# A change to a kernel

A Trainium2 kernel in raw Bass. Each change is traced through the code before it is run; then its result is given, and at the end why.

## The inputs

The reference program's inputs, by name, type and shape:

~~~text
x: float32 [1354, 512]
adj: float32 [1354, 1354]
L0_gnn_weight: float32 [512, 512]
L0_gnn_bias: float32 [512]
L0_ffn_norm_w: float32 [512]
L0_ffn_w_macro: float32 [4, 512]
L0_ffn_w_micro: float32 [4, 2, 512]
L0_ffn_w1: float32 [8, 1024, 512]
L0_ffn_w2: float32 [8, 512, 1024]
~~~

## The kernel

This version passes the check below. Parts that the changes do not touch are left out, as marked.

~~~python
from contextlib import ExitStack
import concourse.bass as bass
from concourse import mybir
from concourse.alu_op_type import AluOpType as ALU
ACT = mybir.ActivationFunctionType
AX = mybir.AxisListType
F32 = mybir.dt.float32
F32R = mybir.dt.float32r
BF16 = mybir.dt.bfloat16
I32 = mybir.dt.int32
U32 = mybir.dt.uint32
P = 128
# ... lines 13 to 15 left out
LOOPS = 2
HALF = 512
def adj_ffn_program(nc, x, adj_t, gnn_w, gnn_b, norm_w, w_route, w1, w2, out):
    N, D = out.shape
    n_tiles = x.shape[0] // P
    last_rows = N - (n_tiles - 1) * P
    E, _, _, F = w1.shape
    G = w_route.shape[2] - E
    PICK = E // G
    KD = D // P
    KF = F // P
    HALVES = F // HALF
    CHUNKS = 2 * KD
    CW = F
    REGION = (n_tiles + 1) * P
    ROW = D + 1 + E
    GT = 4
# ... lines 33 to 40 stand in the diff
            return ctx.enter_context(nc.sbuf_tensor(name, shape, dt))
        def psum(name, shape):
            return ctx.enter_context(nc.psum_tensor(name, shape, F32))
        def sem(name):
            return ctx.enter_context(nc.semaphore(name))
        def dram(name, shape):
# ... lines 47 to 53 stand in the diff
        odd_area = weights[:, 1, :, :].rearrange("p a b -> p (a b)")
        sup = [even_area[:, h * n_tiles * D:(h + 1) * n_tiles * D] for h in range(2)]
        gw0 = 2 * n_tiles * D
        gw = [even_area[:, gw0 + h * KD * D:gw0 + (h + 1) * KD * D] for h in range(2)]
        adj = [[odd_area[:, (2 * b + h) * ADJ:(2 * b + h + 1) * ADJ] for h in range(2)] for b in range(2)]
        adj_raw = [raw[:, b * ADJ:(b + 1) * ADJ] for b in range(2)]
        XR = 4
# ... lines 61 to 66 stand in the diff
        zn = sb("zn", [P, 2, GT, ROW], F32)
        hidden = sb("hidden", [P, F], F32)
        xin = sb("xin", [P, ROW], F32)
        xT = [sb(f"xT_{h}", [P, KD * P], F32R) for h in ("hi", "lo")]
        hT = [sb(f"hT_{h}", [P, KF * P], F32R) for h in ("hi", "lo")]
        y_out = sb("y_out", [P, D], F32)
        y_row = sb("y_row", [P, 1], U32)
        zT = [y_out, sb("zT", [P, KD * P], F32)]
        w_norm = sb("w_norm", [P, D], F32)
        bias = xin[:, 0:D]
        ident = sb("ident", [P, P], F32)
        before = sb("before", [P, P], BF16)
        ones = sb("ones", [P, P], BF16)
        wr = sb("wr", [P, KD, G + E], F32)
        tok = sb("tok", [P, n_tiles + 1], F32)
# ... lines 82 to 86 left out
        eps_rms = sb("eps_rms", [P, 1], F32)
# ... lines 88 to 91 left out
        sumsq = sb("sumsq", [P, LOOPS * n_tiles], F32)
        rms = sb("rms", [P, LOOPS * n_tiles], F32)
        rrms = sb("rrms", [P, LOOPS * n_tiles], F32)
        lg = sb("lg", [P, GT, G + E], F32)
        gt_ = sb("gt", [P, GT, G, G], F32)
        eq_ = sb("eq", [P, GT, G, G], F32)
# ... lines 98 to 105 left out
        esum = sb("esum", [P, GT], F32)
        num = sb("num", [P, GT, G], F32)
        den = sb("den", [P, GT], F32)
        lv = sb("lv", [P, GT, G], F32)
# ... lines 110 to 116 stand in the diff
        n_f = sb("n_f", [1, E], F32)
# ... lines 118 to 122 left out
        pad_table = [sb(f"pad_table{L}", [1, E], I32) for L in range(LOOPS)]
# ... lines 124 to 126 left out
        ht_ps = psum("ht_ps", [P, 2, HALF])
# ... lines 128 to 150 stand in the diff
        s_step = sem("vector_steps")
# ... lines 152 to 163 left out
        s_adjl = sem("adj_lo_made")
# ... lines 165 to 170 stand in the diff
        s_znT = sem("zn_turned")
        s_zT = sem("zT_copied")
        s_lg = sem("logits_made")
        s_lgt = sem("logits_taken")
# ... lines 175 to 178 left out
        s_slot = sem("slots_made")
        s_table = sem("tables_made")
        s_padt = sem("pad_tile_made")
        s_wh = sem("weight_hi_made")
        s_wl = sem("weight_lo_made")
# ... lines 184 to 194 left out
        s_y = sem("y_summed")
# ... lines 196 to 202 stand in the diff
        def w2_part(par, h, kf):
            c0 = KD * CW + kf * D
            return weights[:, par, h, c0:c0 + D]
# ... lines 206 to 209 left out
        def table_value(eng, L, e):
            cell = tile_table[L][0:1, e:e + 1] if isinstance(e, int) else tile_table[L][0:1, bass.ds(e, 1)]
            least = (e if isinstance(e, int) else 1) + E * L
            return eng.value_load(cell, min_val=least, max_val=4 * n_tiles * LOOPS)
        def experts(eng, L, tile):
# ... lines 215 to 227 left out
            start = table_value(eng, L, E - 3)
# ... lines 229 to 244 stand in the diff
        @block.sync
        def _(sp):
            def load_x(i):
                if i >= XR:
                    sp.wait_ge(s_xn, i - XR + 1)
                sp.dma_start(x_raw[i % XR], x[i * P:(i + 1) * P, :]).then_inc(s_x[i % XR], 16)
# ... lines 251 to 254 left out
            def load_residual(i):
                b = i % 2
# ... lines 257 to 264 stand in the diff
                if i == 0:
                    sp.dma_start(gw_raw.rearrange("p (k n) -> p k n", k=KD),
# ... lines 267 to 269 left out
            sp.dma_start(bias, gnn_b.partition_broadcast(P)).then_inc(s_const, 16)
            sp.dma_start(w_norm[:], norm_w.partition_broadcast(P)).then_inc(s_const, 16)
            sp.dma_start(wr[:], w_route.rearrange("k p n -> p k n")).then_inc(s_const, 16)
            for i in range(XR, n_tiles):
                load_x(i)
            load_residual(0)
            load_residual(1)
# ... lines 277 to 335 stand in the diff
            pool.iota(tok_i, [[P, n_tiles + 1]], base=0, channel_multiplier=1)
# ... lines 337 to 364 stand in the diff
            def split_hi(dst, src, ready):
                act.copy(dst, src).then_inc(ready, 1)
            def std_of(i):
                act.wait_ge(s_var, i + 1)
                act.activation(std[:, i:i + 1], mv[:, i, 1:2], ACT.Sqrt, bias=eps_ln[:, 0:1]).then_inc(s_std, 1)
            def adj_hi(i):
                act.wait_ge(s_adj[i % 2], 16 * (i // 2 + 1))
# ... lines 372 to 383 stand in the diff
                    act.wait_ge(s_lg, n - 1)
                act.copy(zT[n % 2][:], turn_ps[n % 2][:]).then_inc(s_zT, 1)
            def exps(Q, nt):
                act.wait_ge(s_exi, Q + 1)
                act.activation(ex[:, 0:nt, :], ex_in[:, 0:nt, :], ACT.Exp).then_inc(s_exo, 1)
            def load_chunk(en, c):
                w, k = (w1, c) if c < KD else (w2, c - KD)
                src = w[en, k] if isinstance(en, int) else w[bass.ds(en, 1), k, :, :].rearrange("a p n -> p (a n)")
                act.dma_start(raw_chunk(c), src).then_inc(s_raw[c], 16)
# ... lines 393 to 403 stand in the diff
                    if j >= 2:
                        act.wait_ge(s_sup, j - 1)
                    split_hi(hT[0][:, j % 2 * D:(j % 2 + 1) * D], turn_ps[j % 2][:], s_xnh)
# ... lines 407 to 430 stand in the diff
                act.wait_ge(s_raw[c], 16)
                split_hi(chunk(0, 0, c), raw_chunk(c), s_wh)
                act.wait_ge(s_wl, c + 1)
# ... lines 434 to 451 stand in the diff
                    split_hi(xT[0][:], xt_ps[:], s_xh)
                def tile(g, e, par, first, prev, start):
                    more = first and not (L == LOOPS - 1 and isinstance(e, int) and e == E - 1)
                    load = first and not (L == LOOPS - 1 and isinstance(e, int) and e >= E - 2)
                    en = e + E * L
                    def next_hi(c):
                        act.wait_ge(s_raw[c], 16 * (en + 2) if isinstance(en, int) else en * 16 + 32)
# ... lines 459 to 467 left out
                    for half in range(HALVES):
                        act.wait_ge(s_h, g * HALVES + (half + 1))
# ... lines 470 to 476 left out
                    if load:
                        for c in range(KD):
                            act.wait_ge(s_wl, en * CHUNKS + (CHUNKS + c + 1))
                            load_chunk((e + 2) % E if isinstance(e, int) else e + 2, c)
                    for half in range(HALVES):
                        act.wait_ge(s_ht, g * HALVES + (half + 1))
                        split_hi(hT[0][:, half * HALF:(half + 1) * HALF], ht_ps[:, half, :], s_hh)
                    if more:
# ... lines 485 to 493 stand in the diff
        def _(pe):
            def turn(dst, src, kd0, n, ready):
                for k in range(n):
                    m = pe.transpose(dst[:, k * P:(k + 1) * P], src[:, (kd0 + k) * P:(kd0 + k + 1) * P], ident[:])
                m.then_inc(ready, 1)
            def product(dst, pairs, ready):
                for k, ((ah, al), (bh, bl)) in enumerate(pairs):
                    pe.matmul(dst, ah, bh, start=(k == 0), stop=False)
# ... lines 502 to 517 stand in the diff
                m.then_inc(s_lg, 1)
            def ranks(Q, nt):
                pe.wait_ge(s_mask, Q + 1)
                pe.matmul(rk_ps[:, 0:(nt + 1) * E], before[:], mask[:, 0:nt + 1, :].rearrange("p t e -> p (t e)"),
                          start=True, stop=True)
                for t in range(nt):
# ... lines 524 to 528 left out
            for i in range(n_tiles + 1):
# ... lines 530 to 534 left out
                if i >= 1:
# ... lines 536 to 541 left out
                    c0 = j % 2 * D
# ... lines 543 to 546 left out
            for i in range(n_tiles + 4):
                if i < n_tiles:
                    pe.wait_ge(s_adjl, i + 1)
                    if i >= 2:
                        pe.wait_ge(s_x1, i - 1)
                    product(h_ps[:, i % 2, :],
                            [([adj[i % 2][h][:, j * P:(j + 1) * P] for h in range(2)],
                              [sup[h][:, j * D:(j + 1) * D] for h in range(2)]) for j in range(n_tiles)], s_conv)
# ... lines 555 to 574 stand in the diff
                    pe.wait_ge(s_xin, g * 16 + 16 * (L + 1))
                    turn(xt_ps, xin, 0, KD, s_xt)
                def y_product(nxt, par, chunks):
                    pe.wait_ge(s_wl, chunks)
                    pe.wait_ge(s_yt, nxt)
                    for half in range(HALVES):
                        pe.wait_ge(s_hl, nxt * HALVES + (half + 1))
# ... lines 582 to 587 left out
                def tile(g, e, par, first, prev, start):
                    en = e + E * L
                    if first:
                        pe.wait_ge(s_wl, en * CHUNKS + KD)
# ... lines 592 to 599 left out
                    for half in range(HALVES):
                        pe.wait_ge(s_silu, g * HALVES + (half + 1))
                        turn(ht_ps[:, half, :], hidden, half * KD, KD, s_ht)
                turn_x(table_value(pe, L, 0))
                ended = experts(pe, L, tile)
                y_product(ended, (E - 1) % 2, E * (L + 1) * CHUNKS)
        @block.vector
        def _(dve):
            steps = [0]
            def step(ins):
                steps[0] += 1
                ins.then_inc(s_step, 1)
                dve.wait_ge(s_step, steps[0])
            def lo(dst, src, hi, ready):
                dve.tensor_tensor(dst, src, hi.bitcast(F32), ALU.subtract).then_inc(ready, 1)
            def moments(i, src):
                step(dve.bn_stats(stats[:, i, :], src))
                dve.bn_aggr(mv[:, i, :], stats[:, i, :]).then_inc(s_var, 1)
            def normalise(i, dst, src, ready):
                dve.wait_ge(s_std, i + 1)
                step(dve.reciprocal(rstd[:, i:i + 1], std[:, i:i + 1]))
                dve.tensor_scalar(dst, src, mv[:, i, 0:1], rstd[:, i:i + 1], ALU.subtract,
                                  ALU.mult).then_inc(ready, 1)
# ... lines 623 to 642 stand in the diff
                u = lg[:, t_, G:].rearrange("p t (g k) -> p t g k", k=PICK)
                step(dve.tensor_reduce(top[:, t_], macro, AX.X, ALU.max))
                step(dve.tensor_tensor(d1[:, t_, :], u[:, :, :, 0], u[:, :, :, 1], ALU.subtract))
# ... lines 646 to 657 stand in the diff
                step(dve.tensor_tensor(flat_g(gt_), flat_g(gt_), flat_g(eq_), ALU.add))
                step(dve.tensor_reduce(rank[:, t_, :], gt_[:, t_, :, :], AX.X, ALU.add))
                dve.tensor_tensor(pick[:, t_, :, 0], u[:, :, :, 0], u[:, :, :, 1], ALU.is_ge)
                step(dve.tensor_tensor(pick[:, t_, :, 1], u[:, :, :, 0], u[:, :, :, 1], ALU.is_lt))
                for s in range(2):
                    ins = dve.scalar_tensor_tensor(
                        out=chosen[s][:, t_, :].rearrange("p t (g k) -> p (t g) k", k=PICK),
                        in0=bc(rank[:, t_, :].rearrange("p t g -> p (t g)").unsqueeze(2), [P, nt * G, PICK]),
                        scalar=float(s), in1=pick[:, t_, :, :].rearrange("p t g k -> p (t g) k"),
                        op0=ALU.is_equal, op1=ALU.mult)
                step(ins)
                dve.memset(mask[:, nt, :], 0.0)
                full = nt - 1 if tiles[-1] == n_tiles - 1 else nt
                ins = dve.tensor_tensor(mask[:, 0:full, :], chosen[0][:, 0:full, :], chosen[1][:, 0:full, :], ALU.add)
                if full < nt:
                    step(dve.tensor_tensor(placed[0][:, full, :], chosen[0][:, full, :], chosen[1][:, full, :],
                                           ALU.add))
                    ins = dve.tensor_scalar(mask[:, full, :], placed[0][:, full, :], valid[:, 0:1], None, ALU.mult)
# ... lines 676 to 682 stand in the diff
                step(dve.scalar_tensor_tensor(out=num[:, t_, :], in0=rank[:, t_, :], scalar=2.0, in1=ex[:, t_, 0:G],
                                              op0=ALU.is_lt, op1=ALU.mult))
                step(dve.tensor_reduce(den[:, t_], num[:, t_, :], AX.X, ALU.add))
                step(dve.scalar_tensor_tensor(out=den[:, t_], in0=esum[:, t_], scalar=EPS, in1=den[:, t_],
                                              op0=ALU.mult, op1=ALU.add))
                step(dve.reciprocal(den[:, t_], den[:, t_]))
                step(dve.tensor_scalar(lv[:, t_, :], ex[:, t_, G:], EPS, 1.0 + EPS, ALU.mult, ALU.add))
                step(dve.reciprocal(lv[:, t_, :], lv[:, t_, :]))
                step(dve.tensor_tensor(num[:, t_, :], num[:, t_, :], bc(den[:, t_].unsqueeze(2), [P, nt, G]),
# ... lines 692 to 700 stand in the diff
                    ins = dve.tensor_tensor(placed[s][:, t_, :], place[:, t_, :], chosen[s][:, t_, :], ALU.mult)
                step(ins)
                for s in range(2):
# ... lines 704 to 710 stand in the diff
                step(dve.tensor_scalar(n_i[:], n_f[:], float(P - 1), None, ALU.add))
                step(dve.tensor_scalar(n_t[:], n_i[:], P.bit_length() - 1, None, ALU.logical_shift_right))
                step(dve.tensor_scalar(pre[0][:, 4:], n_t[:], 1.0, None, ALU.max))
                for k in range(3):
                    step(dve.tensor_tensor(pre[k + 1][:, 4:], pre[k][:, 4:], pre[k][:, 4 - 2 ** k:4 + E - 2 ** k],
                                           ALU.add))
                dve.tensor_copy(tile_table[L][:, 0:1], tiles_before[:])
# ... lines 718 to 725 stand in the diff
            for k in range(4):
# ... lines 727 to 739 left out
            dve.nop().then_inc(s_yt, 1)
# ... lines 741 to 749 stand in the diff
                if i < n_tiles:
# ... lines 751 to 753 left out
                if i >= 1:
# ... lines 755 to 757 left out
                    lo(hT[1][:, c], turn_ps[j % 2][:], hT[0][:, c], s_xnl)
                    if j >= 1:
# ... lines 760 to 795 stand in the diff
                lo(chunk(1, par, c), raw_chunk(c), chunk(0, par, c), s_wl)
# ... lines 797 to 816 stand in the diff
                        weight_lo(0, c, 0)
# ... lines 818 to 823 left out
                def take_y(nxt):
# ... lines 825 to 827 left out
                    dve.tensor_scalar(y_out[:], y_ps[:], meta_y[:, 1:2], None, ALU.mult).then_inc(s_yt, 1)
                def tile(g, e, par, first, prev, start):
# ... lines 830 to 847 left out
                    for half in range(HALVES):
                        c = slice(half * HALF, (half + 1) * HALF)
                        dve.wait_ge(s_hh, g * HALVES + (half + 1))
# ... lines 851 to 856 left out
                dve.wait_ge(s_meta, first_tile + (L + 1))
# ... lines 858 to 868 stand in the diff
    from concourse.bass_utils import run_bass_kernel_spmd
    x, adj, w1, w2 = (np.asarray(a) for a in (x, adj, L0_ffn_w1, L0_ffn_w2))
    N, D = x.shape
    E, F, _ = w1.shape
# ... lines 873 to 892 left out
~~~

## The check

Each version is built for the chip and then run in the instruction-level simulator with its race detector on. The run must end, and the outputs must be finite and agree with the reference within bounds. A version can fail by a data race, a semaphore race, a deadlock, NaN or inf, wrong values, a read of memory that it has not written, or a refusal by the build. The simulator fills memory that was never written with NaN and refuses most reads of bytes that still belong to an earlier tile.

## Change 1, to the kernel above

~~~diff
--- before.py
+++ after.py
@@ -33,8 +33,7 @@
     groups = [list(range(a, min(a + GT, n_tiles))) for a in range(0, n_tiles, GT)]
     NQ = len(groups)
     ADJ = n_tiles * P
-    FLAT = N * D // P
-    PIECE = FLAT // 4
+    assert NQ == 3 and len(groups[-1]) * ROW <= 2 * F
     N_LN = 2 * n_tiles
     with ExitStack() as ctx:
         def sb(name, shape, dt):
@@ -47,7 +46,7 @@
             return nc.dram_tensor(name, shape, F32, kind="Internal").ap()
         regions = dram("regions", (E * REGION, ROW))
         z_rows = dram("z_rows", (n_tiles * P + P, D))
-        x1_rows = dram("x1_rows", (n_tiles * P, D))
+        sum_rows = dram("sum_rows", (n_tiles * P + P, D))
         weights = sb("weights", [P, 2, 2, CHUNKS * CW], F32R)
         raw = sb("raw", [P, CHUNKS * CW], F32)
         even_area = weights[:, 0, :, :].rearrange("p a b -> p (a b)")
@@ -61,6 +60,9 @@
         x_raw = [raw[:, 2 * ADJ + b * D:2 * ADJ + (b + 1) * D] for b in range(XR)]
         gw_raw = raw[:, 2 * ADJ + XR * D:2 * ADJ + (XR + KD) * D]
         col0 = 2 * ADJ + (XR + KD) * D
+        z_buf = [raw[:, CHUNKS * CW - (2 - b) * D:CHUNKS * CW - (1 - b) * D] for b in range(2)]
+        LATE = CHUNKS - 2
+        raw_rows = raw[:, LATE * CW:]
         diff = raw[:, col0:col0 + P].bitcast(I32)
         tok_i = raw[:, col0 + P:col0 + P + n_tiles + 1].bitcast(I32)
         base_i = raw[:, col0 + 2 * P:col0 + 2 * P + E].bitcast(I32)
@@ -110,7 +112,7 @@
         place = sb("place", [P, GT, E], F32)
         placed = [sb(f"placed{s}", [P, GT, E], F32) for s in range(2)]
         slot_f = sb("slot_f", [P, 2, GT], F32)
-        slots = [sb(f"slots{b}", [P, 2, GT], U32) for b in range(2)]
+        slots = [sb(f"slots{q}", [P, 2, GT], U32) for q in range(NQ)]
         meta_next = sb("meta_next", [P, 1 + E], F32)
         meta_tile = sb("meta_tile", [P, 1 + E], F32)
         meta_y = sb("meta_y", [P, 2], F32)
@@ -128,23 +130,23 @@
         lg_ps = psum("lg_ps", [P, HALF])
         rk_ps = psum("rk_ps", [P, HALF])
         turn_ps = [xt_ps, y_ps]
+        LG = GT * (G + E)
         rk = rk_ps[:, 0:(GT + 1) * E].rearrange("p (t e) -> p t e", e=E)
         s_gw = sem("gw_loaded")
         s_const = sem("const_loaded")
         s_x = [sem(f"x_loaded{b}") for b in range(XR)]
         s_adj = [sem(f"adj_loaded{b}") for b in range(2)]
         s_res = [sem(f"residual_loaded{b}") for b in range(2)]
-        s_x1st = [sem(f"x1_stored{b}") for b in range(2)]
+        s_sumst = [sem(f"sum_stored{b}") for b in range(2)]
         s_zst = [sem(f"z_stored{b}") for b in range(2)]
-        s_zin = [sem(f"z_loaded{b}") for b in range(2 * GT)]
+        s_zin = [sem(f"z_loaded{i}") for i in range(n_tiles)]
         s_padz = sem("pad_rows_cleared")
         s_pad = sem("pads_filled")
-        s_disp = [sem(f"dispatched{b}") for b in range(2)]
+        s_disp = [sem(f"dispatched{q}") for q in range(NQ)]
         s_xin = sem("xin_loaded")
         s_raw = [sem(f"chunk_loaded{c}") for c in range(CHUNKS)]
-        s_added = sem("y_added")
-        s_fx = sem("x1_reloaded")
-        s_fz = [sem(f"z_reloaded{k}") for k in range(4)]
+        s_zadd = sem("y_added_to_z")
+        s_sumadd = sem("y_added_to_sum")
         s_out = sem("out_stored")
         s_iota = sem("iotas_made")
         s_made = sem("constants_made")
@@ -165,6 +167,7 @@
         s_conv = sem("convolution_summed")
         s_x1 = sem("x1_made")
         s_z = sem("z_made")
+        s_sum = sem("x1_plus_z_made")
         s_ss = sem("squares_summed")
         s_rms = sem("rms_made")
         s_zn = sem("zn_made")
@@ -196,7 +199,6 @@
         s_yt = sem("y_taken")
         s_begun = sem("y_adding")
         s_yf = sem("y_out_free")
-        s_final = sem("final_added")
         def w1_part(par, h, kd, half):
             c0 = kd * CW + half * HALF
             return weights[:, par, h, c0:c0 + HALF]
@@ -229,16 +231,12 @@
             for e in range(E - 3, E):
                 start = one(e, e % 2, start, True)
             return start
-        def dispatched(b, below):
-            return sum(2 * 16 * len(groups[q % NQ]) for q in range(below) if q % 2 == b)
-        def z_loads(Q, t):
-            return sum(q % 2 == Q % 2 and t < len(groups[q % NQ]) for q in range(NQ, Q + 1))
-        def flat(rows):
-            return rows.rearrange("r c -> (r c)").rearrange("(p f) -> p f", p=P)
-        def z_flat(k):
-            if k < 2:
-                return raw[:, FLAT + k * PIECE:FLAT + (k + 1) * PIECE]
-            return zn[:].rearrange("p a t c -> p (a t c)")[:, (k - 2) * PIECE:(k - 1) * PIECE]
+        def rows_buffer(L, q, t, c0=0, c1=ROW):
+            if q < 2 or L == 0:
+                return zn[:, q % 2, t, c0:c1]
+            return raw_rows[:, t * ROW + c0:t * ROW + c1]
+        def dispatched(q, L):
+            return 2 * 16 * len(groups[q]) * (L + 1)
         def rows_of(t):
             return last_rows if t == n_tiles - 1 else P
         block = ctx.enter_context(nc.Block())
@@ -257,8 +255,7 @@
                 if i < 2:
                     sp.wait_ge(s_xnT, n_tiles)
                 else:
-                    sp.wait_ge(s_x1st[b], 16 * (i // 2))
-                    sp.wait_ge(s_z, i - 1)
+                    sp.wait_ge(s_sumst[b], 16 * (i // 2))
                 sp.dma_start(hidden[:, b * D:(b + 1) * D], x[i * P:(i + 1) * P, :]).then_inc(s_res[b], 16)
             for i in range(XR):
                 load_x(i)
@@ -277,59 +274,59 @@
             for i in range(n_tiles):
                 if i + 2 < n_tiles:
                     load_adj(i + 2)
-                sp.wait_ge(s_x1, i + 1)
-                sp.dma_start(x1_rows[i * P:(i + 1) * P, :], hidden[:, i % 2 * D:(i % 2 + 1) * D]
-                             ).then_inc(s_x1st[i % 2], 16)
                 sp.wait_ge(s_z, i + 1)
-                sp.dma_start(z_rows[i * P:(i + 1) * P, :], zn[:, i // GT % 2, i % GT, 0:D]
-                             ).then_inc(s_zst[i % 2], 16)
+                sp.dma_start(z_rows[i * P:(i + 1) * P, :], z_buf[i % 2]).then_inc(s_zst[i % 2], 16)
+                sp.wait_ge(s_sum, i + 1)
+                sp.dma_start(sum_rows[i * P:(i + 1) * P, :], hidden[:, i % 2 * D:(i % 2 + 1) * D]
+                             ).then_inc(s_sumst[i % 2], 16)
                 if i + 2 < n_tiles:
                     load_residual(i + 2)
             for L in range(LOOPS):
                 if L > 0:
-                    sp.wait_ge(s_added, ended * 16)
+                    sp.wait_ge(s_zadd, ended * 16)
                     for q, tiles in enumerate(groups):
-                        Q = NQ * L + q
+                        if q == 2:
+                            sp.wait_ge(s_wl, (E * L + 1) * CHUNKS)
                         for t, i in enumerate(tiles):
-                            if t == 0:
-                                sp.wait_ge(s_disp[Q % 2], dispatched(Q % 2, Q))
-                            sp.dma_start(zn[:, Q % 2, t, 0:D], z_rows[i * P:(i + 1) * P, :]
-                                         ).then_inc(s_zin[Q % 2 * GT + t], 16)
+                            sp.dma_start(rows_buffer(L, q, t, 0, D), z_rows[i * P:(i + 1) * P, :]
+                                         ).then_inc(s_zin[i], 16)
                 sp.wait_ge(s_padt, L + 1)
                 if L == 0:
-                    sp.dma_start(z_rows[n_tiles * P:, :], hidden[:, 0:D]).then_inc(s_padz, 16)
+                    for rows in (z_rows, sum_rows):
+                        sp.dma_start(rows[n_tiles * P:, :], zn[:, 1, 0, 0:D]).then_inc(s_padz, 16)
+                def fill_pads(e):
+                    cell = pad_table[L][0:1, e:e + 1] if isinstance(e, int) else pad_table[L][0:1, bass.ds(e, 1)]
+                    first_pad = sp.value_load(cell, min_val=0, max_val=(E - 1) * REGION + N)
+                    sp.dma_start(regions[bass.ds(first_pad, P), :], zn[:, 1, 0, :]).then_inc(s_pad, 16)
                 sp.wait_ge(s_table, L + 1)
-                for e in range(E):
-                    first_pad = sp.value_load(pad_table[L][0:1, e:e + 1], min_val=0, max_val=(E - 1) * REGION + N)
-                    sp.dma_start(regions[bass.ds(first_pad, P), :], hidden[:, 0:ROW]).then_inc(s_pad, 16)
-                sp.wait_ge(s_pad, 16 * E * (L + 1))
-                sp.wait_ge(s_padz, 16)
-                for b in range(2):
-                    sp.wait_ge(s_disp[b], dispatched(b, NQ * (L + 1)))
+                fill_pads(0)
+                sp.wait_ge(s_padz, 32)
+                for q in range(NQ):
+                    sp.wait_ge(s_disp[q], dispatched(q, L))
                 def load_tile(g, e, par, first, prev, start):
                     if prev or L > 0:
                         sp.wait_ge(s_xt, g + L)
                         sp.wait_ge(s_meta, g + L)
+                    if first:
+                        sp.wait_ge(s_pad, e * 16 + 16 * (E * L + 1))
                     row = e * REGION if first else e * REGION + (g - start) * P
                     if not isinstance(row, int):
                         row = nc.s_assert_within(row, 0, (E - 1) * REGION + ADJ, skip_runtime_bounds_check_because=
                                                  "g is one of the expert's tiles, of which there are at most n_tiles")
                     src = regions[row:row + P, :] if isinstance(row, int) else regions[bass.ds(row, P), :]
                     sp.dma_start(xin[:], src).then_inc(s_xin, 16)
+                    if first and not (isinstance(e, int) and e == E - 1):
+                        fill_pads(e + 1)
                 ended = experts(sp, L, load_tile)
                 load_tile(ended, E - 1, 1, True, True, ended)
-            sp.wait_ge(s_wl, LOOPS * E * CHUNKS)
-            sp.dma_start(raw[:, 0:FLAT], flat(x1_rows[0:N, :])).then_inc(s_fx, 16)
-            sp.wait_ge(s_added, ended * 16)
-            for k in range(4):
-                sp.dma_start(z_flat(k), flat(z_rows[0:N, :])[:, k * PIECE:(k + 1) * PIECE]).then_inc(s_fz[k], 16)
-            for k in range(4):
-                sp.wait_ge(s_final, k + 1)
-                sp.dma_start(flat(out)[:, k * PIECE:(k + 1) * PIECE], raw[:, k * PIECE:(k + 1) * PIECE]
+            sp.wait_ge(s_sumadd, ended * 16)
+            for k in range(2):
+                sp.dma_start(out[k * N // 2:(k + 1) * N // 2, :], sum_rows[k * N // 2:(k + 1) * N // 2, :]
                              ).then_inc(s_out, 16)
-            sp.wait_ge(s_x1st[0], 16 * ((n_tiles + 1) // 2))
-            sp.wait_ge(s_x1st[1], 16 * (n_tiles // 2))
-            sp.wait_ge(s_out, 64)
+            for b in range(2):
+                sp.wait_ge(s_zst[b], 16 * ((n_tiles + 1 - b) // 2))
+                sp.wait_ge(s_sumst[b], 16 * ((n_tiles + 1 - b) // 2))
+            sp.wait_ge(s_out, 32)
         @block.gpsimd
         def _(pool):
             pool.iota(diff, [[1, P]], base=0, channel_multiplier=-1)
@@ -337,28 +334,32 @@
             pool.iota(base_i, [[REGION, E]], base=0, channel_multiplier=0).then_inc(s_iota, 1)
             for L in range(LOOPS):
                 for q, tiles in enumerate(groups):
-                    Q = NQ * L + q
-                    pool.wait_ge(s_slot, Q + 1)
+                    pool.wait_ge(s_slot, NQ * L + q + 1)
                     for t, i in enumerate(tiles):
                         n = rows_of(i)
                         for s in range(2):
                             pool.indirect_dma_start(
-                                regions, bass.IndirectOffsetOnAxis(ap=slots[Q % 2][0:n, s, t:t + 1], axis=0),
-                                zn[0:n, Q % 2, t, :], None).then_inc(s_disp[Q % 2], 16)
+                                regions, bass.IndirectOffsetOnAxis(ap=slots[q][0:n, s, t:t + 1], axis=0),
+                                rows_buffer(L, q, t)[0:n, :], None).then_inc(s_disp[q], 16)
                 if L == 0:
-                    pool.wait_ge(s_padz, 16)
+                    pool.wait_ge(s_padz, 32)
                     for b in range(2):
                         pool.wait_ge(s_zst[b], 16 * ((n_tiles + 1 - b) // 2))
+                        pool.wait_ge(s_sumst[b], 16 * ((n_tiles + 1 - b) // 2))
                 pool.wait_ge(s_table, L + 1)
                 first_tile = table_value(pool, L, 0)
                 ended = table_value(pool, L, E)
+                last = L + 1 == LOOPS
                 with pool.Fori(first_tile, ended) as g:
                     pool.wait_ge(s_yt, g + 2)
                     pool.sem_inc(s_begun)
-                    pool.indirect_dma_start(
-                        z_rows, bass.IndirectOffsetOnAxis(ap=y_row[:, 0:1], axis=0),
-                        y_out[:], None, compute_op=ALU.add).then_inc(s_added, 16)
-                    pool.wait_ge(s_added, g * 16 + 16)
+                    for rows, added in [(sum_rows, s_sumadd)] if last else [(z_rows, s_zadd), (sum_rows, s_sumadd)]:
+                        pool.indirect_dma_start(
+                            rows, bass.IndirectOffsetOnAxis(ap=y_row[:, 0:1], axis=0),
+                            y_out[:], None, compute_op=ALU.add).then_inc(added, 16)
+                    if not last:
+                        pool.wait_ge(s_zadd, g * 16 + 16)
+                    pool.wait_ge(s_sumadd, g * 16 + 16)
                     pool.nop().then_inc(s_yf, 1)
         @block.scalar
         def _(act):
@@ -372,12 +373,14 @@
                 if i >= 2:
                     act.wait_ge(s_conv, i - 1)
                 split_hi(adj[i % 2][0], adj_raw[i % 2], s_adjh)
-            def rms_of(n, buf, t):
-                act.activation(ht_ps[:, 0, :], zn[:, buf, t, 0:D], ACT.Square,
-                               accum_out=sumsq[:, n:n + 1]).then_inc(s_ss, 1)
-                act.wait_ge(s_ss, n + 1)
-                act.activation(rms[:, n:n + 1], sumsq[:, n:n + 1], ACT.Sqrt, scale=1.0 / D,
-                               bias=eps_rms[:, 0:1]).then_inc(s_rms, 1)
+            def square(n, src):
+                if n >= 2:
+                    act.wait_ge(s_ss, n - 1)
+                act.activation(ht_ps[:, n % 2, :], src, ACT.Square, accum_out=sumsq[:, n:n + 1]).then_inc(s_ss, 1)
+            def root(n, count):
+                act.wait_ge(s_ss, n + count)
+                act.activation(rms[:, n:n + count], sumsq[:, n:n + count], ACT.Sqrt, scale=1.0 / D,
+                               bias=eps_rms[:, 0:1]).then_inc(s_rms, count)
             def copy_zT(n):
                 act.wait_ge(s_znT, n + 1)
                 if n >= 2:
@@ -393,11 +396,10 @@
             act.wait_ge(s_gw, 16)
             split_hi(gw[0], gw_raw, s_gwh)
             act.wait_ge(s_made, 1)
+            std_of(0)
             for i in range(n_tiles + 1):
-                if i < n_tiles:
-                    std_of(i)
-                if i in (2, 4):
-                    adj_hi(i // 2 - 1)
+                if i + 1 < n_tiles:
+                    std_of(i + 1)
                 if i >= 1:
                     j = i - 1
                     act.wait_ge(s_xnT, j + 1)
@@ -407,24 +409,32 @@
                     if j >= 1:
                         act.wait_ge(s_sup, j)
                         split_hi(sup[0][:, (j - 1) * D:j * D], h_ps[:, (j - 1) % 2, :], s_suph)
+                if i in (3, 6):
+                    adj_hi(i // 3 - 1)
             act.wait_ge(s_sup, n_tiles)
             split_hi(sup[0][:, (n_tiles - 1) * D:], h_ps[:, (n_tiles - 1) % 2, :], s_suph)
             for i in range(n_tiles + 4):
-                if i >= 1 and i + 1 < n_tiles:
-                    adj_hi(i + 1)
+                if i + 2 < n_tiles:
+                    adj_hi(i + 2)
                 if i < n_tiles:
                     std_of(n_tiles + i)
-                if i == n_tiles - 1:
+                if i == n_tiles - 2:
                     act.wait_ge(s_adjl, n_tiles)
-                    for c in range(CHUNKS):
+                    for c in range(CHUNKS - 1):
                         load_chunk(0, c)
-                if 2 <= i < n_tiles + 2:
-                    copy_zT(i - 2)
+                if i == n_tiles:
+                    act.wait_ge(s_sum, n_tiles)
+                    for b in range(2):
+                        act.wait_ge(s_zst[b], 16 * ((n_tiles + 1 - b) // 2))
+                    load_chunk(0, CHUNKS - 1)
+                if 1 <= i < n_tiles + 1:
+                    copy_zT(i - 1)
                 if i < n_tiles:
                     act.wait_ge(s_z, i + 1)
-                    rms_of(i, i // GT % 2, i % GT)
+                    square(i, z_buf[i % 2])
+                    root(i, 1)
                 for q, tiles in enumerate(groups):
-                    if i == tiles[-1] + 4:
+                    if i == tiles[-1] + 2:
                         exps(q, len(tiles))
             act.wait_ge(s_conv, n_tiles)
             for c in range(CHUNKS):
@@ -434,18 +444,25 @@
                 load_chunk(1, c)
             for L in range(LOOPS):
                 if L > 0:
-                    for i in range(n_tiles + 4):
-                        n = n_tiles * L + i
-                        if 1 <= i < n_tiles + 1:
-                            copy_zT(n - 1)
-                        if i < n_tiles:
-                            Q = NQ * L + i // GT
-                            k = Q % 2 * GT + i % GT
-                            act.wait_ge(s_zin[k], 16 * z_loads(Q, i % GT))
-                            rms_of(n, Q % 2, i % GT)
-                        for q, tiles in enumerate(groups):
-                            if i == tiles[-1] + 4:
-                                exps(NQ * L + q, len(tiles))
+                    n0 = n_tiles * L
+                    for q, tiles in enumerate(groups):
+                        for t, i in enumerate(tiles):
+                            act.wait_ge(s_zin[i], 16 * L)
+                            square(n0 + i, rows_buffer(L, q, t, 0, D))
+                            if i >= GT:
+                                copy_zT(n0 + i - GT)
+                        root(n0 + tiles[0], len(tiles))
+                    waiting = list(range(NQ))
+                    for i in range(n_tiles - GT, n_tiles):
+                        while groups[waiting[0]][-1] + 2 <= i:
+                            q = waiting.pop(0)
+                            exps(NQ * L + q, len(groups[q]))
+                        copy_zT(n0 + i)
+                    for q in waiting:
+                        exps(NQ * L + q, len(groups[q]))
+                    act.wait_ge(s_disp[2], dispatched(2, L))
+                    for c in range(LATE, CHUNKS):
+                        load_chunk(1, c)
                 act.wait_ge(s_table, L + 1)
                 def x_hi(g):
                     act.wait_ge(s_xt, g + (L + 1))
@@ -485,9 +502,12 @@
                         for c in range(KD, CHUNKS):
                             next_hi(c)
                     if load:
-                        for c in range(KD, CHUNKS):
+                        for c in range(KD, LATE if isinstance(e, int) and e == E - 1 else CHUNKS):
                             act.wait_ge(s_wl, en * CHUNKS + (CHUNKS + c + 1))
                             load_chunk((e + 2) % E if isinstance(e, int) else e + 2, c)
+                if L == 0:
+                    for b in range(2):
+                        act.wait_ge(s_sumst[b], 16 * ((n_tiles + 1 - b) // 2))
                 x_hi(table_value(act, L, 0))
                 experts(act, L, tile)
         @block.tensor
@@ -502,16 +522,16 @@
                     pe.matmul(dst, ah, bl, start=False, stop=False)
                     m = pe.matmul(dst, al, bh, start=False, stop=(k == len(pairs) - 1))
                 m.then_inc(ready, 1)
-            def turn_zn(n, buf, t):
+            def turn_zn(n, q, t):
                 pe.wait_ge(s_zn, n + 1)
                 if n >= 2:
                     pe.wait_ge(s_zT, n - 1)
-                turn(turn_ps[n % 2], zn[:, buf, t, :], 0, KD, s_znT)
+                turn(turn_ps[n % 2], rows_buffer(n // n_tiles, q, t), 0, KD, s_znT)
             def logits(n, Q, t):
                 pe.wait_ge(s_zT, n + 1)
-                if t == 0 and Q > 0:
-                    pe.wait_ge(s_lgt, Q)
-                c0 = t * (G + E)
+                if t == 0 and Q > 1:
+                    pe.wait_ge(s_lgt, Q - 1)
+                c0 = Q % 2 * LG + t * (G + E)
                 for k in range(KD):
                     m = pe.matmul(lg_ps[:, c0:c0 + G + E], zT[n % 2][:, k * P:(k + 1) * P], wr[:, k, :],
                                   start=(k == 0), stop=(k == KD - 1))
@@ -555,20 +575,20 @@
                 if 2 <= i < n_tiles + 2:
                     logits(i - 2, (i - 2) // GT, (i - 2) % GT)
                 if 1 <= i < n_tiles + 1:
-                    turn_zn(i - 1, (i - 1) // GT % 2, (i - 1) % GT)
+                    turn_zn(i - 1, (i - 1) // GT, (i - 1) % GT)
                 for q, tiles in enumerate(groups):
-                    if i == tiles[-1] + 4:
+                    if i == tiles[-1] + 3:
                         ranks(q, len(tiles))
             for L in range(LOOPS):
                 if L > 0:
                     for i in range(n_tiles + 4):
                         n = n_tiles * L + i
                         if i < n_tiles:
-                            turn_zn(n, (NQ * L + i // GT) % 2, i % GT)
+                            turn_zn(n, i // GT, i % GT)
                         if 1 <= i < n_tiles + 1:
                             logits(n - 1, NQ * L + (i - 1) // GT, (i - 1) % GT)
                         for q, tiles in enumerate(groups):
-                            if i == tiles[-1] + 4:
+                            if i == tiles[-1] + 3:
                                 ranks(NQ * L + q, len(tiles))
                 pe.wait_ge(s_table, L + 1)
                 def turn_x(g):
@@ -623,20 +643,19 @@
             def adj_lo(i):
                 dve.wait_ge(s_adjh, i + 1)
                 lo(adj[i % 2][1], adj_raw[i % 2], adj[i % 2][0], s_adjl)
-            def make_zn(n, buf, t):
-                dve.wait_ge(s_rms, n + 1)
-                step(dve.reciprocal(rrms[:, n:n + 1], rms[:, n:n + 1]))
-                z = zn[:, buf, t, 0:D]
-                dve.scalar_tensor_tensor(out=z, in0=z, scalar=rrms[:, n:n + 1], in1=w_norm[:], op0=ALU.mult,
+            def make_zn(n, dst, src):
+                dve.scalar_tensor_tensor(out=dst, in0=src, scalar=rrms[:, n:n + 1], in1=w_norm[:], op0=ALU.mult,
                                          op1=ALU.mult).then_inc(s_zn, 1)
+            def rrms_of(n, count):
+                dve.wait_ge(s_rms, n + count)
+                step(dve.reciprocal(rrms[:, n:n + count], rms[:, n:n + count]))
             def bc(ap, shape):
                 return ap.broadcast_to(shape)
             def route_a(Q, tiles):
                 nt = len(tiles)
-                buf = Q % 2
                 t_ = slice(0, nt)
                 dve.wait_ge(s_lg, n_tiles * (Q // NQ) + tiles[-1] + 1)
-                dve.tensor_copy(lg[:, t_, :].rearrange("p t e -> p (t e)"), lg_ps[:, 0:nt * (G + E)]
+                dve.tensor_copy(lg[:, t_, :].rearrange("p t e -> p (t e)"), lg_ps[:, Q % 2 * LG:Q % 2 * LG + nt * (G + E)]
                                 ).then_inc(s_lgt, 1)
                 dve.wait_ge(s_lgt, Q + 1)
                 macro = lg[:, t_, 0:G]
@@ -646,12 +665,10 @@
                 dve.tensor_tensor(ex_in[:, t_, 0:G], macro, bc(top[:, t_].unsqueeze(2), [P, nt, G]), ALU.subtract)
                 dve.scalar_tensor_tensor(out=ex_in[:, t_, G:], in0=d1[:, t_, :], scalar=-1.0, in1=d1[:, t_, :],
                                          op0=ALU.mult, op1=ALU.min).then_inc(s_exi, 1)
-                for t in range(nt):
-                    other = bc(lg[:, t, 0:G].unsqueeze(1), [P, G, G])
-                    own = bc(lg[:, t, 0:G].unsqueeze(2), [P, G, G])
-                    dve.tensor_tensor(gt_[:, t, :, :], other, own, ALU.is_gt)
-                    ins = dve.tensor_tensor(eq_[:, t, :, :], other, own, ALU.is_equal)
-                step(ins)
+                other = bc(macro.unsqueeze(2), [P, nt, G, G])
+                own = bc(macro.unsqueeze(3), [P, nt, G, G])
+                dve.tensor_tensor(gt_[:, t_, :, :], other, own, ALU.is_gt)
+                step(dve.tensor_tensor(eq_[:, t_, :, :], other, own, ALU.is_equal))
                 flat_g = lambda a: a[:, t_, :, :].rearrange("p t g k -> p t (g k)")
                 low = bc(lower[:].rearrange("p g k -> p (g k)").unsqueeze(1), [P, nt, G * G])
                 step(dve.tensor_tensor(flat_g(eq_), flat_g(eq_), low, ALU.mult))
@@ -676,7 +693,7 @@
                 ins.then_inc(s_mask, 1)
             def route_b(Q, tiles):
                 nt = len(tiles)
-                buf = Q % 2
+                L, q = divmod(Q, NQ)
                 t_ = slice(0, nt)
                 dve.wait_ge(s_exo, Q + 1)
                 step(dve.tensor_reduce(esum[:, t_], ex[:, t_, 0:G], AX.X, ALU.add))
@@ -692,9 +709,9 @@
                                        ALU.mult))
                 step(dve.tensor_tensor(num[:, t_, :], num[:, t_, :], lv[:, t_, :], ALU.mult))
                 for t, i in enumerate(tiles):
-                    dve.tensor_tensor(zn[:, buf, t, D + 1:].rearrange("p (g k) -> p g k", k=PICK),
+                    dve.tensor_tensor(rows_buffer(L, q, t, D + 1).rearrange("p (g k) -> p g k", k=PICK),
                                       bc(num[:, t, :].unsqueeze(2), [P, G, PICK]), pick[:, t, :, :], ALU.mult)
-                dve.tensor_copy(zn[:, buf, t_, D:D + 1].rearrange("p t a -> p (t a)"), tok[:, tiles[0]:tiles[-1] + 1])
+                    dve.tensor_copy(rows_buffer(L, q, t, D, D + 1), tok[:, i:i + 1])
                 dve.wait_ge(s_rank, Q + 1)
                 step(dve.tensor_tensor(place[:, t_, :], rk[:, t_, :], bc(base[:].unsqueeze(1), [P, nt, E]), ALU.add))
                 for s in range(2):
@@ -704,7 +721,7 @@
                     ins = dve.tensor_reduce(slot_f[:, s, t_], placed[s][:, t_, :], AX.X, ALU.add)
                 step(ins)
                 step(dve.tensor_tensor(base[:], base[:], rk[:, nt, :], ALU.add))
-                dve.tensor_copy(slots[buf][:, :, t_], slot_f[:, :, t_]).then_inc(s_slot, 1)
+                dve.tensor_copy(slots[q][:, :, t_], slot_f[:, :, t_]).then_inc(s_slot, 1)
             def tables(L):
                 step(dve.tensor_copy(pad_table[L][:], base[0:1, :]))
                 step(dve.tensor_tensor(n_f[:], base[0:1, :], base0[0:1, :], ALU.subtract))
@@ -718,8 +735,9 @@
                 step(dve.tensor_scalar(tile_table[L][:, 1:], pre[3][:, 4:], tiles_before[:, 0:1], None, ALU.add))
                 dve.tensor_tensor(tiles_before[:], tiles_before[:], pre[3][:, 3 + E:], ALU.add).then_inc(s_table, 1)
             def pad_tile(L):
-                step(dve.memset(hidden[:, 0:ROW], 0.0))
-                dve.tensor_copy(hidden[:, D:D + 1], tok[:, n_tiles:n_tiles + 1]).then_inc(s_padt, 1)
+                dve.wait_ge(s_disp[1], dispatched(1, L))
+                step(dve.memset(zn[:, 1, 0, :], 0.0))
+                dve.tensor_copy(zn[:, 1, 0, D:D + 1], tok[:, n_tiles:n_tiles + 1]).then_inc(s_padt, 1)
             dve.memset(ones[:], 1.0)
             dve.memset(eps_ln[:], LN_EPS)
             dve.memset(eps_rms[:], RMS_EPS)
@@ -741,9 +759,9 @@
             dve.nop().then_inc(s_yf, 1)
             dve.nop().then_inc(s_hl, HALVES)
             for i in range(n_tiles + 1):
-                if i < n_tiles:
-                    dve.wait_ge(s_x[i % XR], 16 * (i // XR + 1))
-                    moments(i, x_raw[i % XR])
+                for j in range(i if i == 0 else i + 1, min(i + 2, n_tiles)):
+                    dve.wait_ge(s_x[j % XR], 16 * (j // XR + 1))
+                    moments(j, x_raw[j % XR])
                 if i == 0:
                     dve.wait_ge(s_gwh, 1)
                     lo(gw[1], gw_raw, gw[0], s_gwl)
@@ -760,36 +778,37 @@
                         c = slice((j - 1) * D, j * D)
                         dve.wait_ge(s_suph, j)
                         lo(sup[1][:, c], h_ps[:, (j - 1) % 2, :], sup[0][:, c], s_supl)
-                if i in (3, 5):
-                    adj_lo((i - 3) // 2)
+                if i in (4, 7):
+                    adj_lo(i // 3 - 1)
             c = slice((n_tiles - 1) * D, n_tiles * D)
             dve.wait_ge(s_suph, n_tiles)
             lo(sup[1][:, c], h_ps[:, (n_tiles - 1) % 2, :], sup[0][:, c], s_supl)
             dve.wait_ge(s_const, 48)
             for i in range(n_tiles + 4):
-                if 1 <= i < n_tiles + 1:
-                    j = i - 1
-                    dve.wait_ge(s_zst[j % 2], 16 * (j // 2 + 1))
-                    make_zn(j, j // GT % 2, j % GT)
                 if i < n_tiles:
                     half = hidden[:, i % 2 * D:(i % 2 + 1) * D]
+                    z = z_buf[i % 2]
                     dve.wait_ge(s_conv, i + 1)
                     dve.wait_ge(s_res[i % 2], 16 * (i // 2 + 1))
                     step(dve.tensor_tensor(half, h_ps[:, i % 2, :], half, ALU.add))
                     dve.tensor_tensor(half, half, bias, ALU.add).then_inc(s_x1, 1)
                     dve.wait_ge(s_x1, i + 1)
                     moments(n_tiles + i, half)
-                if i >= 1 and i + 1 < n_tiles:
-                    adj_lo(i + 1)
-                if i < n_tiles:
-                    Q = i // GT
-                    if Q >= 2 and i % GT == 0:
-                        dve.wait_ge(s_disp[Q % 2], dispatched(Q % 2, Q))
-                    normalise(n_tiles + i, zn[:, Q % 2, i % GT, 0:D], half, s_z)
+                    if i + 2 < n_tiles:
+                        adj_lo(i + 2)
+                    if i >= 2:
+                        dve.wait_ge(s_zst[i % 2], 16 * (i // 2))
+                    normalise(n_tiles + i, z, half, s_z)
+                    dve.wait_ge(s_z, i + 1)
+                    rrms_of(i, 1)
+                    if i % GT == 0 and i // GT == 2:
+                        dve.wait_ge(s_disp[0], dispatched(0, 0))
+                    make_zn(i, rows_buffer(0, i // GT, i % GT, 0, D), z)
+                    dve.tensor_tensor(half, half, z, ALU.add).then_inc(s_sum, 1)
                 for q, tiles in enumerate(groups):
+                    if i == tiles[-1] + 2:
+                        route_a(q, tiles)
                     if i == tiles[-1] + 3:
-                        route_a(q, tiles)
-                    if i == tiles[-1] + 4:
                         route_b(q, tiles)
             def weight_lo(par, c, en):
                 dve.wait_ge(s_wh, en * CHUNKS + (c + 1))
@@ -797,20 +816,18 @@
             for L in range(LOOPS):
                 if L > 0:
                     step(dve.tensor_copy(base[:], base0[:]))
-                    for i in range(n_tiles + 4):
-                        n = n_tiles * L + i
-                        if i < n_tiles:
-                            make_zn(n, (NQ * L + i // GT) % 2, i % GT)
-                        for q, tiles in enumerate(groups):
-                            if i == tiles[-1] + 3:
-                                route_a(NQ * L + q, tiles)
-                            if i == tiles[-1] + 4:
-                                route_b(NQ * L + q, tiles)
+                    for q in range(NQ + 2):
+                        if q < NQ:
+                            n = n_tiles * L + groups[q][0]
+                            rrms_of(n, len(groups[q]))
+                            for t in range(len(groups[q])):
+                                make_zn(n + t, rows_buffer(L, q, t, 0, D), rows_buffer(L, q, t, 0, D))
+                        if q >= 2:
+                            route_b(NQ * L + q - 2, groups[q - 2])
+                        if 1 <= q <= NQ:
+                            route_a(NQ * L + q - 1, groups[q - 1])
                 tables(L)
                 dve.wait_ge(s_table, L + 1)
-                if L == 0:
-                    for b in range(2):
-                        dve.wait_ge(s_x1st[b], 16 * ((n_tiles + 1 - b) // 2))
                 pad_tile(L)
                 if L == 0:
                     for c in range(CHUNKS):
@@ -858,11 +875,6 @@
                 dve.tensor_copy(meta_tile[:], meta_next[:]).then_inc(s_moved, 1)
                 ended = experts(dve, L, tile)
                 take_y(ended)
-            dve.wait_ge(s_fx, 16)
-            for k in range(4):
-                dve.wait_ge(s_fz[k], 16)
-                part = raw[:, k * PIECE:(k + 1) * PIECE]
-                dve.tensor_tensor(part, part, z_flat(k), ALU.add).then_inc(s_final, 1)
 def kernel(x, adj, L0_gnn_weight, L0_gnn_bias, L0_ffn_norm_w, L0_ffn_w_macro, L0_ffn_w_micro, L0_ffn_w1, L0_ffn_w2):
     import numpy as np
     import concourse.bacc as bacc
~~~

### Trace

1. Hunks in order.
- Head: drops FLAT/PIECE, asserts NQ == 3 and a last group of at most 2F columns.
- DRAM: `x1_rows` becomes `sum_rows`, with pad rows.
- `raw` views: `z_buf` (last two D blocks), `raw_rows` (chunks 6 and 7).
- `slots` per group; `LG`; semaphores `s_sumst`, `s_zadd`, `s_sumadd`, `s_sum`, per-tile `s_zin`, per-group `s_disp`.
- Helpers `rows_buffer`, `dispatched(q, L)`.
- sync: stores from `z_buf` and `hidden`, pads from `zn[:, 1, 0]` one expert ahead, direct output copy.
- gpsimd: accumulates into two DRAM arrays.
- scalar: `square`/`root`, shifted `adj_hi`, late chunk loads.
- tensor: `lg_ps` split into two column ranges, ranks one trip earlier.
- vector: separate z, sum, batched compares, new loop order, final add removed.

2. Sizes. `xt_ps` holds KD*P columns; the prefix over offsets 1, 2, 4 implies E=8, PICK=2 gives G=4. With D=512, F=1024: ROW=521, CHUNKS=8, `raw` has 8192 columns. NQ=3 and k*521 <= 2048 give 9 to 11 tiles. `z_buf` starts at 7168, the start of chunk 7; `raw_rows` at 6144. At 10 tiles the scratch ends at 2560+4096+264=6920, below `z_buf`. At 11 it ends at 7176, but those are iota scratch, consumed to make the constants before the second loop. No fault.

3. Is `z_buf` reused too early? Trip 2 waits `s_zst[0] >= 16`, the store of z 0. ACT's `square(0)` preceded `root(0)`, awaited by `rrms_of(0, 1)`; DVE's own reads are earlier, and the `step` waits that follow them cover them. Chunk 7 is loaded only after `act.wait_ge(s_sum, n_tiles)` and both full `s_zst` totals, with `root` having awaited the last square. Closed by those waits.

4. `hidden`: bias add, wait `s_x1`, moments, `normalise`, wait `s_z`, then `dve.tensor_tensor(half, half, z, ALU.add)`. SP stores after `s_sum`, and residual i+2 waits `s_sumst[b] >= 16*(i//2)` with i the later tile. Before the experts ACT waits both full `s_sumst` totals. Arithmetic: sum = x1+z, then y of both loops is added; z_rows needs only loop 0's y. This equals x1 plus final z.

5. First-loop cycle check. Prologue `adj_hi(0)`, `(1)` at trips 3 and 6, `adj_lo` at 4 and 7; the main loop continues with i+2. At trip 5: PE does product(5), logits(3), turn_zn(4); ACT copies zT 4; DVE makes z 5 and runs route_a(0), needing s_lg 4, which logits(3) gives. At trip 6 PE runs ranks(0), DVE route_b(0). At trip 8 DVE awaits `s_disp[0]` = 128, already enabled by trip 6. No cycle.

6. Second-loop cycle check, 10 tiles. ACT: squares 0..3, root(4), squares 4..7 with zT 0..3, root(4), squares 8, 9 with zT 4, 5, root(2). DVE: zn group 0; zn group 1, route_a(3); zn group 2, route_b(3), route_a(4). ACT then runs exps(3) before zT 6; at i=9 exps(4) before zT 9. route_a(4) needs local tile 7's logits, which need zT 7, copied at i=7. Closed. Ranks end at trip 12 of 14.

7. Does `raw_rows` collide with weights? SP waits `s_wl >= (8+1)*8 = 72`: 8 initial chunks plus 64 made during loop 0. Expert 7 loads chunks only below LATE; ACT loads chunks 6 and 7 after `s_disp[2]`. That dispatch total follows every compute read of the rows. Closed.

8. Pads: `pad_tile` waits `s_disp[1]`; SP waits `s_padt`. Each fill e+1 is issued after fill e was awaited, so one is in flight; loop 1 expert 0 waits 16*9=144. All eight finish before loop 1 reloads `zn[:, 1]`. Region e and e+1 are disjoint. The helper that iterates the experts is partly left out, but `first` gates each fill e+1.

9. gpsimd: `s_yf` rises only after the waits on every add; per-array adds are serial. Output waits `s_sumadd >= ended*16` and both row halves cover N. Closed. The batched compare has three free dimensions, matching three-dimensional patterns; its output row count is nt*G*G. Legal on what is stated.

10. `lg_ps = psum("lg_ps", [P, HALF])` is 512 fp32, one 2 KiB bank. Logits now go to `c0 = Q % 2 * LG + t * (G + E)`, LG=48: groups use columns 0..47 and 48..95 of that same bank. The wait was `Q > 0: wait s_lgt Q`; it is now `Q > 1: wait s_lgt Q - 1`. Is DVE's copy of group 0 ordered before PE's logits(4)?

11. Follow it. DVE trip 5 copies columns 0..47 after `s_lg >= 4`, incrementing `s_lgt`. PE trip 6 runs product(6), needing adjl 7 (DVE trip 4) and x1 5 (DVE trip 4). Logits(4) then needs zT 5, copied on ACT trip 5 from turn_zn(4), made from zn 4 of DVE trip 4. ACT's preceding std wait needs only moments of DVE trip 5, which precede the copy. Q=1 skips the `s_lgt` wait. Nothing orders the copy against logits(4).

12. Loop 1 makes it denser. DVE makes zn for local tiles 4 to 7, then copies group 3 columns. PE has the same tiles' zn ready and runs logits of tiles 4 to 7 with only `s_lgt >= 3`, met in loop 0. The copy of group 3 and the matmuls of group 4 are unordered, in one bank, on all 128 partitions.

13. Do disjoint columns save it? The Trainium skill's PSUM page says a TensorE write and a VectorE read in one bank and quadrant collide even at disjoint columns, with an error and mostly wrong reads, and that bank access must be guarded by semaphore per bank and quadrant. Bytes do not overlap, and the `start=True` clearing of written-bits is harmless since each logits group is finished before the next. So only the bank rule is broken.

14. Other PSUM: `square` alternates two `ht_ps` banks with `s_ss`, both ACT writes, and loop 1's follow the finished experts through `s_zadd`. `rk_ps`: route_b(Q) precedes route_a(Q+1) everywhere, so the next ranks come after the read. Neither adds a fault.

15. Ranking: the one fault found is the unordered PE write against DVE read in the `lg_ps` bank, first possible at trips 5 and 6 of the first loop. An overlap in time is possible rather than forced on every schedule, and the fault would escape a check that compares bytes only. Everything else closes, so the forecast is a PSUM bank conflict, with real doubt.

Verdict before the run: it fails with a data race (chance of passing: 45 in 100).

### Result

The version failed with a data race.

~~~text
PsumBankConflict: PSUM bank conflict (core 0): DVE READ(lg_ps) and the earlier PE WRITE(lg_ps) both use PSUM bank 6, partitions 0-31, and nothing orders them: the earlier instruction is PE instruction #447 and engine DVE is only synchronized with PE instructions through #410.
Prior Instruction I-3492 :  PE Matmult out=[dt.float32@lg_ps_set+48:[[512, 128], [1, 12]]] in=[dt.float32@wr_set+36:[[48, 128], [1, 12]], dt.float32@y_out_set+384:[[512, 128], [1, 128]]] start_tensor_calc=False stop_tensor_calc=True tile_size=(128, 128) tile_position=(0, 0)  update:S[logits_made]++1
Current Instruction I-6537 : DVE TensorCopy wait:S[logits_made]>=4 out=[dt.float32@lg_set:[[48, 128], [1, 48]]] in=[dt.float32@lg_ps_set:[[512, 128], [1, 48]]]  update:S[logits_taken]++1
~~~

## Trying a fix

Steps 10 and 11 found this: PE #447 is the last matmul of `logits(4)`, writing bank 6 from column 48, while the DVE copy of columns 0 to 47 covers PE only through #410. All groups share one bank, so each needs the previous group's copy finished first.

~~~diff
--- before.py
+++ after.py
@@ -530,6 +530,6 @@
             def logits(n, Q, t):
                 pe.wait_ge(s_zT, n + 1)
-                if t == 0 and Q > 1:
-                    pe.wait_ge(s_lgt, Q - 1)
+                if t == 0 and Q > 0:
+                    pe.wait_ge(s_lgt, Q)
                 c0 = Q % 2 * LG + t * (G + E)
                 for k in range(KD):
~~~

The wait puts every write of a group after the previous group's read, in both loops. The risk is a cycle. In loop 0, `route_a(0)` at trip 5 needs nothing from PE trip 6. In loop 1, `route_a(3)` needs only `logits` of local tile 3, and `route_a(4)` follows `ranks(3)` and `exps(3)`, both reachable before local tile 8. The ranks bank is already ordered through `s_mask`. A fault elsewhere that the conflict hid remains possible. Chance of passing: 77 in 100.

The patched version failed with a data race.

~~~text
RaceCondition: Single-core race (core 0)
WRITE(y_out) without proper synchronization with prior op READ(y_out) that updates y_added_to_sum to 384, but this WRITE only waited on y_added_to_sum >= 368. The prior op is SDMA packets on SWDGE queue 0 (qPoolDynamic) engines 0,1,2,3,4,5,6,7,8,9,10,11,12,13,14,15 (#69 on engine 0).
Prior Instruction I-1111 :  PL DMACopy out=[dt.float32@sum_rows_set:[[512, 1536], [1, 512]]] in=[dt.float32@y_out_set:[[512, 128], [1, 512]], dt.uint32@y_row_set:[[1, 128], [1, 1]], R[Pool_last_index_1109]] queue=qPoolDynamic mode=Copy oob_is_err=True cce_op=AluOpType.add single_packet=False ant_dge_precooked=False  update:S[y_added_to_sum]+=16
Current Instruction I-2242 : ACT TensorCopy wait:S[logits_made]>=11 out=[dt.float32@y_out_set:[[512, 128], [1, 512]]] in=[dt.float32@xt_ps_set:[[512, 128], [1, 512]]]  update:S[zT_copied]++1
~~~

### A second try, on top of the first

The first fault is gone; the first patch held, and another fault that it hid now shows. In loop 0 the Pool adds `y_out` to `z_rows` and then to `sum_rows`. The last tile's second add brings `s_sumadd` to 384, but only 368 is ordered before the ACT write. That write is `copy_zT(12)`, whose target `zT[0]` is `y_out`; the 1536 rows give 11 tiles. It follows loop 1's z loads of groups 0 and 1, which wait only `sp.wait_ge(s_zadd, ended * 16)`. That line covered every reader while there was one add per tile. The change's second add leaves one out. A repair must put both adds before reuse. SP's gate precedes every `s_zin`, hence ACT's squares and copies, so one wait there suffices. The final output already waits `s_sumadd`.

~~~diff
--- before.py
+++ after.py
@@ -285,4 +285,5 @@
                 if L > 0:
                     sp.wait_ge(s_zadd, ended * 16)
+                    sp.wait_ge(s_sumadd, ended * 16)
                     for q, tiles in enumerate(groups):
                         if q == 2:
~~~

`ended` tiles each raise `s_sumadd` by 16, so the wait meets 384 exactly, and the Pool needs nothing from SP's reloads to get there. Increments of loop 1 come after the Pool's own wait for the counted ones. ACT inherits the order through `s_zin` before its first even copy. The remaining risk is in loop 1, which has not yet run to its end: the split group in `raw_rows`, late chunk loads and pad fills. Chance of passing: 80 in 100.

The patched version passed the check.

The run confirms both waits together; the bank wait alone stopped at the `y_out` race, and no version here ran on a chip. Both faults are cured. `LG` keeps two column ranges, but a group's logits no longer overlap the previous group's copy. "`route_a(3)` needs only `logits` of local tile 3" is false: in DVE order it also follows group 1's `make_zn`, hence ACT's `root`. "That line covered every reader" fits its predecessor on `s_added`.

## Why change 1 failed

Accesses by different engines to one bank and quadrant must be ordered, even at disjoint columns; this is in both the bank message and the Trainium skill's PSUM page. Before the change the `Q > 0` wait on `s_lgt` supplied that order.

For the second fault, a DMA's source may be overwritten only after the DMA has finished reading it, and a wait on the semaphore of another DMA issued before it is no substitute. The wait on `s_added` was enough while each tile had one add.

A chip would be harmed by the bank fault whenever the two accesses overlap in time: the PSUM page measures an error and mostly wrong reads, even at disjoint columns. No chip run is shown.

The trace in hindsight. Steps 10 to 13 decided the first failure: one bank, disjoint columns, and no `s_lgt` wait at Q = 1.

Step 9's "Closed" and step 15's "Everything else closes" are false. The wait on `s_sumadd` holds back the output and the rise of `s_yf`, but nothing tied loop 0's last add into `sum_rows` to loop 1's `copy_zT`. No printed ACT line waits for `s_yf` before that copy. The first run stopped too early to report this; the second run did, and the patched version adds the wait.

Step 12 is too wide. ACT runs `exps(3)`, which follows group 3's copy, before it copies zT 7 at 11 tiles, the count that the second message implies. That leaves the logits of local tiles 4, 5 and 6, but those of tile 6 come on PE after `ranks(3)`, whose `s_mask` wait follows that copy, so only the logits of local tiles 4 and 5 were unordered against it. Step 6 walked 10 tiles, where the same argument leaves tiles 4 and 5.

Recounted: LG = 48, `dispatched(0, 0)` = 2*16*4 = 128, `s_wl` = 9*8 = 72, pads 16*9 = 144.

The first run settles step 15's doubt about whether the checker objects to disjoint columns: it does. Step 12's second-loop overlap was never reached without the wait; the patched version orders it by the same restored wait. Step 8 leaned partly on the left-out part of `experts`, and said so.

To carry over. When a PSUM buffer is double-buffered by columns and its wait relaxed by one group, check that the two halves lie in different banks; disjoint columns of one bank still need the accesses of any two of PE, ACT and DVE to the same quadrant ordered, here PE writes against DVE reads. When a second DMA is added on the same source, check that each reuse of that source is ordered after both have finished, by a wait of its own or through a chain of waits.
